# A change to a kernel

A Trainium2 kernel in raw Bass. Each change is traced through the code before it is run; then its result is given, and at the end why.

## The inputs

The reference program's inputs, by name, type and shape:

~~~text
x: float32 [2, 512, 128]
ctx_1024: float32 [2, 77, 128]
L0_xattn_in_proj_w: float32 [384, 128]
L0_xattn_in_proj_b: float32 [384]
L0_xattn_out_w: float32 [128, 128]
L0_xattn_out_b: float32 [128]
L0_xattn_score_w: float32 [1, 128]
L0_xattn_score_b: float32 [1]
L1_xattn_WQ1: float32 [128, 128]
L1_xattn_WK1: float32 [128, 128]
L1_xattn_WV1: float32 [128, 128]
L1_xattn_WQ2: float32 [128, 128]
L1_xattn_WK2: float32 [128, 128]
L1_xattn_WV2: float32 [128, 128]
L1_xattn_W_ff1: float32 [128, 512]
L1_xattn_b_ff1: float32 [512]
L1_xattn_W_ff2: float32 [512, 128]
L1_xattn_b_ff2: float32 [128]
L1_xattn_g1: float32 [128]
L1_xattn_be1: float32 [128]
L1_xattn_g2: float32 [128]
L1_xattn_be2: float32 [128]
L1_xattn_g3: float32 [128]
L1_xattn_be3: float32 [128]
L2_xattn_ln1_g: float32 [128]
L2_xattn_ln1_b: float32 [128]
L2_xattn_sa_wq: float32 [128, 128]
L2_xattn_sa_bq: float32 [128]
L2_xattn_sa_wk: float32 [128, 128]
L2_xattn_sa_bk: float32 [128]
L2_xattn_sa_wv: float32 [128, 128]
L2_xattn_sa_bv: float32 [128]
L2_xattn_sa_wo: float32 [128, 128]
L2_xattn_sa_bo: float32 [128]
L2_xattn_ln2_g: float32 [128]
L2_xattn_ln2_b: float32 [128]
L2_xattn_ca_wq: float32 [128, 128]
L2_xattn_ca_bq: float32 [128]
L2_xattn_ca_wk: float32 [128, 128]
L2_xattn_ca_bk: float32 [128]
L2_xattn_ca_wv: float32 [128, 128]
L2_xattn_ca_bv: float32 [128]
L2_xattn_ca_wo: float32 [128, 128]
L2_xattn_ca_bo: float32 [128]
L2_xattn_ln3_g: float32 [128]
L2_xattn_ln3_b: float32 [128]
L2_xattn_fc1_w: float32 [128, 512]
L2_xattn_fc1_b: float32 [512]
L2_xattn_fc2_w: float32 [512, 128]
L2_xattn_fc2_b: float32 [128]
L3_xattn_ln1_g: float32 [128]
L3_xattn_ln1_b: float32 [128]
L3_xattn_ln2_g: float32 [128]
L3_xattn_ln2_b: float32 [128]
L3_xattn_ln3_g: float32 [128]
L3_xattn_ln3_b: float32 [128]
L3_xattn_a1_wq: float32 [128, 128]
L3_xattn_a1_wk: float32 [128, 128]
L3_xattn_a1_wv: float32 [128, 128]
L3_xattn_a1_wo: float32 [128, 128]
L3_xattn_a1_bo: float32 [128]
L3_xattn_a2_wq: float32 [128, 128]
L3_xattn_a2_wk: float32 [128, 128]
L3_xattn_a2_wv: float32 [128, 128]
L3_xattn_a2_wo: float32 [128, 128]
L3_xattn_a2_bo: float32 [128]
L3_xattn_ff_w1: float32 [128, 1024]
L3_xattn_ff_b1: float32 [1024]
L3_xattn_ff_w2: float32 [512, 128]
L3_xattn_ff_b2: float32 [128]
L3_xattn_d_q1: float32 [1]
L3_xattn_d_k1: float32 [1]
L3_xattn_d_v1: float32 [1]
L3_xattn_d_w1: float32 [1]
L3_xattn_d_q2: float32 [1]
L3_xattn_d_k2: float32 [1]
L3_xattn_d_v2: float32 [1]
L3_xattn_d_w2: float32 [1]
~~~

## The kernel

This version passes the check below. Parts that the changes do not touch are left out, as marked.

~~~python
from contextlib import ExitStack
import numpy as np
import concourse.bass as bass
from concourse import mybir
F32 = mybir.dt.float32
# ... lines 6 to 11 stand in the diff
P = 128
D = 128
B, N, M = 2, 512, 77
H = 16
DH = D // H
QB = N // P
T = B * QB
NT = B * N
U = B * H
TOPK = 10
FF = 512
FC = FF // P
# ... lines 24 to 27 left out
QMAX = 255.0
ZERO_POINT = 128.0
HEAD_SCALE = float(np.float32(DH ** -0.5))
ONE_SCALE = float(np.float32(1.0) / np.sqrt(np.float32(D)))
COLUMNS = [("L0_xattn_in_proj_b", 2), ("L0_xattn_score_w", 1), ("L1_xattn_b_ff1", 4),
# ... lines 33 to 38 left out
NCOL = sum(n for _, n in COLUMNS)
COL = {}
for _name, _n in COLUMNS:
    COL[_name] = sum(m for k, m in COLUMNS[:len(COL)])
ROWS = ["L0_bv", "L0_xattn_out_b", "L2_xattn_ca_bv"]
SPREAD = ["L1_xattn_g1", "L1_xattn_be1", "L1_xattn_g2", "L1_xattn_be2", "L1_xattn_g3", "L1_xattn_be3",
          "L2_xattn_sa_bv", "L1_xattn_b_ff2", "L2_xattn_sa_bo", "L2_xattn_ca_bo", "L2_xattn_fc2_b",
          "L3_xattn_a1_bo", "L3_xattn_a2_bo", "L3_xattn_ff_b2"]
BIAS = {"L1.ff": "L1_xattn_b_ff2", "L2.ca0": "L2_xattn_sa_bo", "L2.co": "L2_xattn_ca_bo", "L2.ff": "L2_xattn_fc2_b",
# ... lines 48 to 70 left out
PAIRS = 2 * B * V * QB
# ... lines 72 to 74 left out
FIRST_STATE_AT, FIRST_PROJECTED_AT, FIRST_TURNED_AT, FIRST_QUERIES_AT, FIRST_SWAPPED_AT = 19, 20, 24, 27, 28
MAX_SLOT = (1, 2, 0, 1, 2, 0, 1, 2) + (2, 0, 0, 1, 2, 0, 1, 2)
SCORE_SLOT = (2, 0, 1, 2, 0, 1, 1, 2) + (2, 0, 1, 2, 0, 1, 2, 0)
# ... lines 78 to 88 stand in the diff
        m = 0
        while m < M:
            block, p = divmod(h * M + m, P)
# ... lines 92 to 94 left out
def rope_tables():
# ... lines 96 to 98 left out
    return np.stack([np.tile(np.concatenate([c, c]), (H, 1)), np.tile(np.concatenate([-s, s]), (H, 1))])
def build(nc, ins, out, stop=99):
    ctx = ExitStack()
    with ctx:
        def sb(name, shape, dt=F32):
            return ctx.enter_context(nc.sbuf_tensor(name, shape, dt))
        sems = {}
        families = {
            "one": (["L1.sa", "L1.ca"], dict(s=T, exp=T, t=T, pt=T, o=T, m=T, x=T)),
            "heads": (["L2.sa", "L2.ca"], dict(sc=0, max=4 * T, maxT=B * V, qs=B * V, s=8 * T, e=8 * T,
                                               pv=4 * T, o=B * V, ot=B * V, out=B * V)),
# ... lines 110 to 124 left out
        def S(name):
            name = shared.get(name, (name, 0))[0]
            if name not in sems:
                sems[name] = ctx.enter_context(nc.semaphore(name.replace(".", "_")))
            return sems[name]
# ... lines 130 to 132 left out
        col_rows = sb("col_rows", [NCOL, P])
        cols = sb("cols", [P, NCOL])
        rows = sb("rows", [1, len(ROWS), D])
# ... lines 136 to 146 left out
        ident, ident16 = sb("ident", [P, P]), sb("ident16", [P, P], BF16)
        swap = sb("swap", [P, P])
# ... lines 149 to 160 left out
        xT = sb("xT", [P, NT])
        xh = sb("xh", [P, T, D])
# ... lines 163 to 167 left out
        hid = e_buf[:, :, :].rearrange("p a (c n) -> p (a c) n", n=NT)
        gel = sb("gel", [P, 2, N])
        st = sb("st", [P, T, 6])
        mv = sb("mv", [P, T, 2])
# ... lines 172 to 178 stand in the diff
        km3 = sb("km3", [P, B, H, M], BF16)
        stats = sb("stats", [P, 8, 16])
        q_stack = sb("q_stack", [P, U * N], BF16)
# ... lines 182 to 184 left out
        cr_pair = sb("cr_pair", [P, 4, H, 2])
        cr_sum, cr_rec = (sb(n, [P, 4, H]) for n in ("cr_sum", "cr_rec"))
# ... lines 187 to 193 stand in the diff
        l0_best = sb("l0_best", [B, 8])
        l0_next = sb("l0_next", [B, 8])
# ... lines 196 to 207 left out
        q_int, k_int = q_stack[:, 0:NT], q_stack[:, NT:2 * NT]
# ... lines 209 to 213 left out
        flat_e = [qk[:, 0:FLAT]]
        flat_e += [e_buf[:, :, :].rearrange("p a n -> p (a n)")[:, i * FLAT:(i + 1) * FLAT] for i in range(2)]
        flat_rows, flat_turned, flat_keys = (
            [a[:, i * FLAT_BLOCKS * P:(i + 1) * FLAT_BLOCKS * P] for a, i in places]
            for places in (((q_stack[:, 10 * NT:], 0), (q_stack[:, 10 * NT:], 1)),
# ... lines 219 to 224 stand in the diff
        neg_max = k_stack[:, 8 * NT:16 * NT].bitcast(F32)
        v_one = sb("v_one", [P, QB, B, H, VW])
        e_ring = [e_buf[:, i // 2, i % 2 * NT:(i % 2 + 1) * NT].rearrange("p (j n) -> p j n", j=2) for i in range(4)]
        e_ring += [t_buf[:, i, :].bitcast(F32).rearrange("p (j n) -> p j n", j=2) for i in range(2)]
        o_sb = v_rows[:, :, :].rearrange("p (k t) d -> p k (t d)", k=2)
        ps = ctx.enter_context(nc.psum_tensor("ps", [P, 8, 512], F32))
        ps_flat = ps[:, :, :].rearrange("p b c -> p (b c)")
        def tile(a, i):
            return a[:, i * P:(i + 1) * P]
        def col(name, k=0):
            return cols[:, COL[name] + k:COL[name] + k + 1]
# ... lines 236 to 239 left out
        def half(a, i):
            return a[:, i * N:(i + 1) * N]
        def half_rows(a, i):
            return a[:, i * QB:(i + 1) * QB, :]
        def turned(n):
            return S(f"L3.turned{n % TURNING}"), 16 * (n // TURNING + 1)
# ... lines 246 to 250 left out
        for layer in ("L1", "L2", "L3"):
# ... lines 252 to 271 left out
        def _(sp):
# ... lines 273 to 284 left out
            sp.dma_start(cos_t[:, :], rope_dram[0]).then_inc(S("rope.loaded"), 16)
            sp.dma_start(sin_t[:, :], rope_dram[1]).then_inc(S("rope.loaded"), 16)
            sp.dma_start(spread[:, :, :].rearrange("p n d -> p (n d)"), ins["spread"].broadcast_to([P, len(SPREAD) * D])
                         ).then_inc(S("spread.loaded"), 16)
            for w1, w2, n1, n2 in ((l1_w1, l1_w2, "L1_xattn_W_ff1", "L1_xattn_W_ff2"),
                                   (l2_w1, l2_w2, "L2_xattn_fc1_w", "L2_xattn_fc2_w"),
                                   (l3_w1, l3_w2, "L3_xattn_ff_w1", "L3_xattn_ff_w2")):
                sp.dma_start(w1[:, :], ins[n1]).then_inc(S("ffw.loaded"), 16)
                sp.dma_start(w2[:, :, :], ins[n2].rearrange("(c p) d -> p c d", p=P)).then_inc(S("ffw.loaded"), 16)
            sp.wait_ge(S("L3.vflat.base"), 1)
            sp.wait_ge(S("ctx.quant"), 2)
# ... lines 296 to 298 left out
            if stop >= 3:
                for n in range(PAIRS):
                    done, value = turned(n)
                    sp.wait_ge(S("ints.rounded"), 2 * (n + 1))
                    if n >= TURNING:
                        sp.wait_ge(S("ints.pt"), n - TURNING + 1)
                    sp.dma_start_transpose(t_turned[n % TURNING].rearrange("p (c q) -> p c q", q=P),
                                           t_rows[n % TURNING].rearrange("p j n -> p (j n)")).then_inc(done, 16)
                for i in range(T):
# ... lines 308 to 314 stand in the diff
                sp.wait_ge(S(final), count(*final.rsplit(".", 1)) + final_each * (k + 1))
                sp.dma_start(half_rows(out_dram, k), half_rows(x, k)).then_inc(S("out.stored"), 16)
            sp.wait_ge(S("out.stored"), 16 * B)
        @block.gpsimd
        def _(pool):
# ... lines 320 to 322 left out
            pool.memset(ident[:, :], 0.0).then_inc(S("const.base"), 1)
            pool.memset(ident16[:, :], 0.0).then_inc(S("const.base"), 1)
            pool.memset(no_weight[:, :], 0.0).then_inc(S("const.base"), 1)
            pool.memset(hide_q[:, :], 0.0).then_inc(S("const.base"), 1)
            pool.memset(head_mask[:, :], 1.0).then_inc(S("const.base"), 1)
            pool.memset(ones_row[:, :], 1.0).then_inc(S("const.base"), 1)
            pool.memset(minus_half[:, :], -0.5).then_inc(S("const.base"), 1)
            for r in range(TOPK):
                pool.memset(ranks[:, r:r + 1], float(r + 1)).then_inc(S("const.base"), 1)
            pool.wait_ge(S("const.base"), 7 + TOPK)
            select(ident[:, :], [[-1, P]], 0, 1, 1.0, ALU.not_equal).then_inc(S("const.made"), 1)
            select(ident16[:, :], [[-1, P]], 0, 1, 1.0, ALU.not_equal).then_inc(S("const.made"), 1)
            select(hide_q[:, :], [[-1, P]], 0, 1, MASKED, ALU.is_ge).then_inc(S("const.made"), 1)
            select(head_mask[:, :], [[-DH, H]], 0, 1, 0.0, ALU.is_ge).then_inc(S("const.made"), 1)
# ... lines 337 to 373 left out
            def add_bias(name, free, k, halves):
                pool.wait_ge(S(free), count(*free.rsplit(".", 1)) + halves)
                bias = spread[:, SPREAD.index(BIAS[name]), :].unsqueeze(1).broadcast_to([P, QB, D])
                pool.tensor_tensor(half_rows(x, k), half_rows(x, k), bias, ALU.add).then_inc(S("add.biased"), 1)
# ... lines 378 to 385 left out
            def value_biases():
                bv = spread[:, SPREAD.index("L2_xattn_sa_bv"), :].rearrange("p (h d) -> p h d", d=DH)
# ... lines 388 to 434 left out
            def shift_pairs():
                def shift(n):
                    c = 2 * (n % 8)
                    pool.wait_ge(S("ints.nm"), n + 1)
                    pool.tensor_scalar(stats[:, 1, c:c + 2], stats[:, 0, c:c + 2], sders[:, 8:9], None, ALU.mult
                                       ).then_inc(S("ints.m"), 1)
                def rounded(n):
                    pool.wait_ge(S("ints.recip"), n // 2 + 1)
                    if n >= TURNING:
                        pool.wait_ge(*turned(n - TURNING))
                    for j in range(2):
                        c = 2 * (n % 8) + j
                        pool.tensor_scalar(t_rows[n % TURNING][:, j, :], e_ring[n % len(e_ring)][:, j, :],
                                          stats[:, 2, c:c + 1], 0.0, ALU.mult, ALU.add).then_inc(S("ints.rounded"), 1)
                for n in range(PAIRS + ROUND_BEHIND):
                    if n < PAIRS:
                        shift(n)
                    if n >= ROUND_BEHIND:
                        rounded(n - ROUND_BEHIND)
                    if n == RSTD_AT:
                        rstds_of("L3.ln2", 0)
# ... lines 456 to 465 stand in the diff
                                       ).then_inc(S("cross.scaled"), 1)
            if stop >= 2:
                diagonals()
                rstds_of("L2.ln2", 1)
                add_bias("L2.co", "L2.ln2.xh", 1, B)
# ... lines 471 to 476 stand in the diff
                for h in range(B):
                    rstds_of("L2.ln3", h)
                    add_bias("L2.ff", "L2.ln3.xh", h, h + 1)
# ... lines 480 to 490 left out
        def _(pe):
            def turn_half(src, ready, k, each=1, bank=None):
                bank = k if bank is None else bank
                pe.wait_ge(S(ready), count(*ready.rsplit(".", 1)) + each * (k + 1))
                for t in range(QB):
                    mm = pe.transpose(ps[:, bank, t * P:(t + 1) * P], src[:, k * QB + t, :], ident[:, :])
                mm.then_inc(S("state.turned"), 1)
# ... lines 498 to 506 left out
            def keep_warm(bank, n, columns):
                for _ in range(n):
                    pe.matmul(ps[:, bank, :], ident16[:, :], columns, start=True, stop=True)
# ... lines 510 to 519 left out
            def single_head():
                def width(i):
                    return (i % QB + 1) * P if i < T else M
                def scores(i):
# ... lines 524 to 526 left out
                    keys = kT[:, b * N:b * N + n] if i < T else kc[:, 1, b * M:(b + 1) * M]
# ... lines 528 to 531 left out
                def turn(i):
# ... lines 533 to 551 left out
                def queries(k):
                    pe.wait_ge(S("state.T"), state("L1.ca", k))
                    project("L1.ca", W["L1_xattn_WQ2"], k, k).then_inc(S("L1.ca.q.mm"), 1)
# ... lines 555 to 568 left out
                zeros = k_stack[:, 8 * NT:8 * NT + N]
# ... lines 570 to 701 left out
            def self_heads(between):
                def scores(m):
# ... lines 704 to 763 left out
            def cross_heads():
                def after(signal, n):
                    pe.wait_ge(S(f"heads.{signal}"), count("L2.ca", signal) + n)
                def maxima(i):
                    at = i // 2 * P
                    for j in range(2):
                        band = 2 * (i % 2) + j
                        r = slice(BAND * band, BAND * (band + 1))
                        mm = pe.matmul(ps[:, 2 * MAX_SLOT[i] + j, 0:V * M], qT[r, at:at + P], km2[r, i // (2 * QB), :, :],
                                       start=True, stop=True)
                    mm.then_inc(S("heads.sc"), 1)
                def shifts(b):
                    head_shifts("L2.ca", 2 * QB * (b + 1), range(b * V, (b + 1) * V), lambda g: g % V)
                def scores(n):
# ... lines 778 to 796 left out
                def turn(g):
# ... lines 798 to 906 left out
            def cross():
                def scores(i):
                    if i >= 2:
                        pe.wait_ge(S("cross.exp"), i - 1)
# ... lines 911 to 913 left out
                    mm.then_inc(S("cross.s"), 1)
                def turned_maxima(i):
                    pe.wait_ge(S("cross.parts"), i + 1)
                    pe.matmul(ps[0:2 * H, 3 * (i % 2) + 2, MAX_AT:MAX_AT + P], max_parts[:, i % 4, :], ident16[:, :],
                              start=True, stop=True).then_inc(S("cross.mt"), 1)
                    again(i, (0, 1))
                def again(i, groups):
                    for g in groups:
                        h0, n = CROSS_GROUPS[g]
                        pe.matmul(ps[:, 3 * (i % 2) + g, 0:n * M], tile(q_int, i), km3[:, i // QB, h0:h0 + n, :],
                                  start=True, stop=False)
                def subtract(i):
                    pe.wait_ge(S("cross.mtsb"), i + 1)
                    again(i, (2,))
                    for g, (h0, n) in enumerate(CROSS_GROUPS):
                        mm = pe.matmul(ps[:, 3 * (i % 2) + g, 0:n * M], max_turned[:, i % 2, :],
                                       over_keys[:, h0:h0 + n, :], start=False, stop=True)
# ... lines 931 to 940 stand in the diff
                    pe.wait_ge(S("cross.q"), 1)
                    pe.wait_ge(S("ints.exp"), 2 * PAIRS)
                    pe.wait_ge(S("L3.over"), 1)
                    for i in range(2):
                        scores(i)
# ... lines 946 to 964 stand in the diff
                            keep_warm(0, 2, half(q_int, 0))
                        if i == T + 2:
                            keep_warm(0, 8, half(q_int, 0))
                        if i == T + 3:
                            keep_warm(0, 6, half(q_int, 0))
                        if i == T + 4:
                            keep_warm(0, 4, half(q_int, 0))
                        if i >= FLAT_VALUES_BEHIND:
# ... lines 973 to 979 stand in the diff
                            keep_warm(0, 5, half(q_int, 0))
                            project_half("L3.co", W["L3_xattn_a2_wo"], 0, 6)
                return first, turned_maxima, subtract, rest
            def queries(k, bank):
                pe.wait_ge(S("state.T"), state("L3.ca", k))
                project("L3.ca", W["L3_xattn_a2_wq"], k, bank).then_inc(S("L3.ca.q.mm"), 1)
            pe.wait_ge(S("const.made"), 7)
            pe.wait_ge(S("x.loaded"), 16)
            for k in range(B):
                for t in range(QB):
# ... lines 990 to 999 stand in the diff
            mm.then_inc(S("cols.turned"), 1)
            pe.wait_ge(S("inproj.loaded"), 32)
# ... lines 1002 to 1012 stand in the diff
            pe.wait_ge(S("ctxw.loaded"), 16)
# ... lines 1014 to 1021 stand in the diff
                    mm = pe.matmul(o, ctxT[:, b * M:(b + 1) * M], wv, start=True, stop=bv is None)
# ... lines 1023 to 1032 stand in the diff
            zeros = k_stack[:, 8 * NT:8 * NT + N]
            pe.wait_ge(S("heads.base"), 1)
            keep_warm(3, 2, zeros)
            pe.wait_ge(S("L0.rank"), 1)
# ... lines 1037 to 1043 stand in the diff
                    mm = pe.matmul(ps[:, 3, b * TOPK:(b + 1) * TOPK], x[:, b * QB + t, :], onehot[:, b, t, :],
                                   start=(t == 0), stop=(t == QB - 1))
            mm.then_inc(S("L0.picked"), 1)
# ... lines 1047 to 1049 left out
                mm.then_inc(S("L0.onehotT.mm"), 1)
            pe.wait_ge(S("L0.kept"), 1)
            keep_warm(2, 2, zeros)
# ... lines 1053 to 1060 stand in the diff
            for b in range(B):
                for c in range(2):
                    mm = pe.matmul(ps[0:80, 7, (2 * b + c) * M:(2 * b + c + 1) * M],
                                   l0_qblk[:, b, c * 80:(c + 1) * 80], kc[:, 0, b * M:(b + 1) * M],
# ... lines 1065 to 1075 stand in the diff
                mm = pe.matmul(ps[:, 4, b * 160:(b + 1) * 160], vc[:, 0, b, :], l0_pt[:, b * 160:(b + 1) * 160],
                               start=True, stop=True)
            mm.then_inc(S("L0.oT.mm"), 1)
# ... lines 1079 to 1087 left out
            pe.wait_ge(S("ctx.rope"), 1)
# ... lines 1089 to 1113 left out
            if stop >= 2:
# ... lines 1115 to 1132 left out
                head_shifts("L2.sa", 4 * T, range(V, B * V), lambda g: g)
                pe.wait_ge(S("L2.sa.ones"), V)
                pe.wait_ge(S("L2.sa.v"), B)
# ... lines 1136 to 1148 stand in the diff
                for k in range(B):
                    turn_half(xh, "L3.ln1.xh", k)
                    qkv("L3.sa", W["L3_xattn_a1_wq"], W["L3_xattn_a1_wk"], W["L3_xattn_a1_wv"], k)
# ... lines 1152 to 1157 left out
                def int_scores(n):
                    pair, b, v, qb = pair_of(n)
                    pe.wait_ge(S("L3.ints"), 2 * (b + 1))
# ... lines 1161 to 1163 left out
                    if n >= 3:
                        pe.wait_ge(S("ints.exp"), 2 * (n - 2))
# ... lines 1166 to 1169 left out
                    mm.then_inc(S("ints.s"), 1)
                def int_outputs(n):
# ... lines 1172 to 1187 left out
                    mm.then_inc(S("ints.pv"), 1)
                first, turned_maxima, subtract, rest = cross()
                for n in range(PAIRS + VALUES_BEHIND):
# ... lines 1191 to 1205 left out
                    if n == CROSS_AT + 1:
                        turned_maxima(0)
                    if n == CROSS_AT + 2:
# ... lines 1209 to 1215 stand in the diff
                project_half("L3.co", W["L3_xattn_a2_wo"], 1, 5)
                gated_feed_forward("L3.ff", l3_w1, l3_w2)
        @block.scalar
        def _(act):
            def copy(o, i, sem):
                act.activation(o, i, ACT.Copy).then_inc(S(sem), 1)
            def state_out(name, g=None, b=None, halves=range(B), bank=None):
                for k in halves:
                    act.wait_ge(S("state.turned"), turnings(name, k))
                    turned_at = k if bank is None else bank
                    if g is None:
                        copy(half(xT, k), ps[:, turned_at, :], "state.T")
                    else:
                        act.activation(half(xT, k), ps[:, turned_at, :], ACT.Identity, scale=g, bias=b
                                       ).then_inc(S("state.T"), 1)
            def project_out(dst, mm, bank, sem, bias=None, halves=range(B)):
                for k in halves:
# ... lines 1233 to 1235 left out
                    else:
                        act.activation(half(dst, k), ps[:, bank + k, :], ACT.Identity, bias=bias).then_inc(S(sem), 1)
            def single_head():
                def width(i):
                    return (i % QB + 1) * P if i < T else M
                def exps(i):
# ... lines 1242 to 1245 left out
                    act.activation(e_buf[:, i % 2, 0:width(i)], ps[:, 2 + i % 2, 0:width(i)], ACT.Exp,
                                   bias=stats[:, 1, at:at + 1], scale=ONE_SCALE, accum_out=stats[:, 2, at:at + 1]
# ... lines 1248 to 1254 left out
                def queries(k):
                    project_out(qT, "L1.ca.q.mm", 0, "L1.ca.q", None, [k])
# ... lines 1257 to 1304 left out
            def cross_exps():
                state_out("L2.ca0", halves=[1], bank=7)
                for n in range(2 * B * V):
                    act.wait_ge(S("heads.s"), count("L2.ca", "s") + n + 1)
                    if n < len(e_ring):
                        act.wait_ge(S("heads.pv"), count("L2.sa", "pv") + 4 * T)
                    else:
                        act.wait_ge(S("heads.pv"), count("L2.ca", "pv") + (n - len(e_ring)) // 2 + 1)
# ... lines 1313 to 1322 left out
            def cross():
                def rounded(i):
# ... lines 1325 to 1331 stand in the diff
                    copy(max_turned[:, i % 2, :], ps[0:2 * H, 3 * (i % 2) + 2, MAX_AT:MAX_AT + P], "cross.mtsb")
                def exps(i):
                    act.wait_ge(S("cross.sub"), i + 1)
                    if i >= len(flat_e):
                        act.wait_ge(S("cross.rounded"), i - len(flat_e) + 1)
# ... lines 1337 to 1339 left out
                    ins.then_inc(S("cross.exp"), 1)
                maxima_out(0)
# ... lines 1342 to 1355 stand in the diff
                        cross_out(0)
                    rounded(i - FLAT_ROUND_BEHIND)
                cross_out(1)
            def cross_out(b):
                act.wait_ge(S("cross.pv"), QB * (b + 1))
                act.activation(half(xT, b), ps[:, 6 + b, :], ACT.Identity, scale=sders[:, 11:12]).then_inc(S("state.T"), 1)
            def outputs_out(b):
                act.wait_ge(S("ints.pv"), PAIRS // B * (b + 1))
                act.activation(half(xT, b), ps[:, 7 - b, :], ACT.Identity, scale=sders[:, 10:11]).then_inc(S("state.T"), 1)
            for k in range(B):
                act.wait_ge(S("L0.turned"), k + 1)
                copy(half(xT, k), ps[:, k, :], "L0.xT")
# ... lines 1368 to 1376 stand in the diff
                else:
                    act.activation(kc[:, layer, :], src, ACT.Identity, bias=bias).then_inc(S("ctx.k"), 1)
                if layer == 2:
                    act.wait_ge(S("L0.flags"), 1)
                    copy(l0_flags, l0_sc, "L0.flags.sb")
                    act.wait_ge(S("heads.base"), 3)
                    copy(vc2[:, :, :, 0:DH], values.rearrange("p (b h d) -> p b h d", b=B, d=DH), "ctx.v")
                else:
                    copy(vc[:, layer, :, :].rearrange("p b d -> p (b d)"), values, "ctx.v")
# ... lines 1386 to 1397 stand in the diff
            for b in range(B):
                copy(l0_ao[:, b, :], ps[0:TOPK, 7 - 2 * b, 0:D], "L0.ao")
# ... lines 1400 to 1406 left out
            if stop >= 2:
# ... lines 1408 to 1417 left out
                for v in range(V):
                    act.activation(k1[:, v, :], kT[:, :], ACT.Identity, scale=band_mask[:, v:v + 1],
                                   bias=band_one[:, v:v + 1]).then_inc(S("L2.sa.ones"), 1)
# ... lines 1421 to 1428 left out
            if stop >= 3:
                state_out("L3.sa", col("L3_xattn_ln1_g"), col("L3_xattn_ln1_b"))
                for n in range(PAIRS):
# ... lines 1432 to 1434 left out
                    for j in range(2):
                        c = 2 * (n % 8) + j
                        act.activation(e_ring[n % len(e_ring)][:, j, :], ps[:, 2 * (n % 3) + j, :], ACT.Exp,
                                       bias=stats[:, 1, c:c + 1], scale=sders[:, 8:9],
# ... lines 1439 to 1445 left out
                for n in range(B * FC):
# ... lines 1447 to 1452 left out
                    act.activation(gel[:, n % 2, :], ps[:, HIDDEN[2 * (n % 2) + 1], :], ACT.Gelu,
                                   bias=col("L3_xattn_ff_b1", FC + c)).then_inc(S("L3.ff.gel"), 1)
        @block.vector
        def _(dve):
            own = [0]
            def then(ins):
                own[0] += 1
                ins.then_inc(S("dve.own"), 1)
                dve.wait_ge(S("dve.own"), own[0])
# ... lines 1462 to 1469 left out
            def normal(name, k, to=None):
                dve.wait_ge(S("ln.rstd"), ln_turn(name, k))
                for t in range(k * QB, (k + 1) * QB):
                    ins = dve.tensor_scalar(xh[:, t, :], x[:, t, :], mv[:, t, 0:1], rstd[:, t:t + 1],
                                            ALU.subtract, ALU.mult)
                ins.then_inc(S(f"{name}.xh"), 1)
                if to is not None:
                    dve.wait_ge(S(f"{name}.xh"), count(name, "xh") + k + 1)
                    dve.tensor_tensor(half_rows(x, k), half_rows(xh, k),
                                      spread[:, to, :].unsqueeze(1).broadcast_to([P, QB, D]), ALU.mult
                                      ).then_inc(S(f"{name}.scaled"), 1)
# ... lines 1481 to 1494 left out
            def cross_queries(k, bank):
                dve.wait_ge(S("L3.ca.q.mm"), k + 1)
                quantise(half(q_int, k), ps[:, bank, :], half(ta, k), sders[:, DQ2:DQ2 + 1]).then_inc(S("L3.ca.q"), 1)
# ... lines 1498 to 1503 left out
            def single_head():
                def width(i):
                    return (i % QB + 1) * P if i < T else M
                def maxima(i):
                    at = i % T
                    dve.wait_ge(S("one.s"), i + 1)
                    then(dve.tensor_reduce(stats[:, 0, at:at + 1], ps[:, 2 + i % 2, 0:width(i)], AX, ALU.max,
                                           negate=True))
                    dve.tensor_scalar(stats[:, 1, at:at + 1], stats[:, 0, at:at + 1], ONE_SCALE, None, ALU.mult
                                      ).then_inc(S("one.m"), 1)
# ... lines 1514 to 1610 left out
            def cross_heads():
                def maxima(i):
                    dve.wait_ge(S("heads.sc"), count("L2.ca", "sc") + i + 1)
                    at = i // 2 * V * P + spare_row(0)
                    c = P + spare_row(1) - spare_row(0)
                    j = 2 * (i % 2) * BAND
                    nm = neg_max[:, at:at + V * c].rearrange("p (v c) -> p v c", c=c)[:, :, j:j + BAND + 1:BAND]
                    s = ps[:, 2 * MAX_SLOT[i]:2 * MAX_SLOT[i] + 2, 0:V * M].rearrange("p j (v m) -> p v j m", v=V)
                    dve.tensor_reduce(nm, s, AX, ALU.max, negate=True).then_inc(S("heads.max"), 1)
# ... lines 1620 to 1674 left out
                normal("L2.ln3", 1)
            def cross():
                def by_head(a):
# ... lines 1678 to 1724 stand in the diff
            dve.tensor_reduce(band_mask[:, :], head_mask[:, :].rearrange("p (j v) -> p v j", v=V), AX, ALU.add
                              ).then_inc(S("bands.made"), 1)
            for v in range(V):
                ins = dve.tensor_reduce(band_one[:, v:v + 1],
                                        ident[:, :].rearrange("p (j c) -> p j c", c=BAND)[:, :, spare_row(v)],
                                        AX, ALU.add)
# ... lines 1731 to 1742 stand in the diff
                dve.scalar_tensor_tensor(sders[:, 8 + k:9 + k], sc(4 * k), HEAD_SCALE, sc(4 * k + 1),
                                         ALU.mult, ALU.mult)
                ins = dve.tensor_tensor(sders[:, 10 + k:11 + k], sc(4 * k + 2), sc(4 * k + 3), ALU.mult)
            then(ins)
            dve.wait_ge(S("L0.scores"), 1)
# ... lines 1748 to 1758 left out
            for b in range(B):
                r = ps[:, 4, 0:QB * B].rearrange("p (t b) -> p t b", b=B)[:, :, b]
                ins = dve.tensor_tensor(onehot[:, b, :, :], r.unsqueeze(2).broadcast_to([P, QB, TOPK]),
# ... lines 1762 to 1771 left out
            then(dve.tensor_scalar(l0_q[:, :], ps[:, 4, 64:64 + B * TOPK], col("L0_xattn_in_proj_b"), None, ALU.add))
            for b in range(B):
                ins = dve.tensor_tensor(
# ... lines 1775 to 1800 left out
            for b in range(B):
                ins = dve.tensor_tensor(l0_od[:, b, :, :],
# ... lines 1803 to 1844 left out
            if stop >= 2:
                def fill_maxima(n):
# ... lines 1847 to 1849 left out
                    for qb in FILLS[f]:
# ... lines 1851 to 1853 left out
                        dve.tensor_reduce(nm, ps[:, FILL_BANK[n]:FILL_BANK[n] + 4, c:c + (qb + 1) * P], AX, ALU.max,
                                          negate=True).then_inc(S("heads.max"), 1)
# ... lines 1856 to 1872 left out
            if stop >= 3:
# ... lines 1874 to 1926 left out
                def maxima(n):
                    c = 2 * (n % 8)
                    dve.wait_ge(S("ints.s"), n + 1)
                    dve.tensor_reduce(stats[:, 0, c:c + 2], ps[:, 2 * (n % 3):2 * (n % 3) + 2, :], AX, ALU.max,
                                      negate=True).then_inc(S("ints.nm"), 1)
# ... lines 1932 to 1936 left out
                def keys(n):
                    dve.wait_ge(*turned(n))
                    if n >= len(t_keys):
                        dve.wait_ge(S("ints.pv"), n - len(t_keys) + 1)
                    dve.tensor_scalar(t_keys[n % len(t_keys)], t_turned[n % TURNING], QMAX, None, ALU.min
                                      ).then_inc(S("ints.pt"), 1)
# ... lines 1943 to 1990 left out
def kernel(**inputs):
# ... lines 1992 to 1996 left out
    rows = [a["L0_xattn_in_proj_b"][2 * P:3 * P]] + [a[name] for name in ROWS[1:]]
# ... lines 1998 to 2005 left out
    arrays, ins = {}, {}
    for name, value in given.items():
        arrays[f"in_{name}"] = value
        ins[name] = nc.dram_tensor(f"in_{name}", value.shape, mybir.dt.from_np(value.dtype),
# ... lines 2010 to 2014 left out
~~~

## The check

Each version is built for the chip and then run in the instruction-level simulator with its race detector on. The run must end, and the outputs must be finite and agree with the reference within bounds. A version can fail by a data race, a semaphore race, a deadlock, NaN or inf, wrong values, a read of memory that it has not written, or a refusal by the build. The simulator fills memory that was never written with NaN and refuses most reads of bytes that still belong to an earlier tile.

## Change 1, to the kernel above

~~~diff
--- before.py
+++ after.py
@@ -6,6 +6,7 @@
 BF16 = mybir.dt.bfloat16
 F16 = mybir.dt.float16
 I16 = mybir.dt.int16
+U8 = mybir.dt.uint8
 ALU = mybir.AluOpType
 ACT = mybir.ActivationFunctionType
 AX = mybir.AxisListType.X
@@ -78,11 +79,14 @@
 HIDDEN_1, OUTPUTS_1 = (2, 3, 4, 5), 6
 HIDDEN_2, OUTPUTS_2 = (2, 3, 0, 1), 4
 WARM_FROM = PAIRS - 4
+CTX_BANK, CTX_ORDER = (0, 6, 7, 2), (1, 2, 0, 3)
 CROSS_GROUPS = [(0, 6), (6, 6), (12, 4)]
 FLAT = H * M
 FLAT_BLOCKS = -(-FLAT // P)
 FLAT_SUMS_BEHIND, FLAT_ROUND_BEHIND, FLAT_KEYS_BEHIND, FLAT_VALUES_BEHIND = 2, 2, 4, 5
 MAX_AT = 320
+BYTE_BASE = 1024.0
+TWO_HIGH = float(np.array([0x64006400], np.uint32).view(np.float32)[0])
 STOP = 3
 def flat_pieces():
     for h in range(H):
@@ -172,7 +176,7 @@
         rstd = sb("rstd", [P, T])
         kc = sb("kc", [P, 4, B * M])
         vc = sb("vc", [M, 4, B, D])
-        vc3 = sb("vc3", [M, B, D], BF16)
+        vc3 = sb("vc3", [M, B, D], F16)
         km2 = sb("km2", [P, B, V, M])
         k12 = sb("k12", [P, B, V, M])
         vc2 = sb("vc2", [M, B, H, VW])
@@ -187,7 +191,7 @@
         max_parts = sb("max_parts", [P, 4, 2 * H], BF16)
         max_turned = sb("max_turned", [2 * H, 2, P], BF16)
         over_keys = kc[0:2 * H, :, :].rearrange("p l m -> p (l m)").bitcast(BF16).rearrange("p (h m) -> p h m", m=M)
-        v_flat = sb("v_flat", [P, B, FLAT_BLOCKS, D], BF16)
+        v_flat = sb("v_flat", [P, B, FLAT_BLOCKS, D], F16)
         z3 = sb("z3", [P, 3])
         l0_sc, l0_left, l0_zero, tokrank = (e_buf[0:B, 0, k * N:(k + 1) * N] for k in range(4))
         l0_flags = t_buf[0:B, 0, 0:N]
@@ -219,6 +223,11 @@
                            ((q_stack[:, 10 * NT:], 2), (q_stack[:, 10 * NT:], 3), (k_stack[:, (2 * TURNING + 4) * NT:], 0)),
                            ((k_stack, 0), (k_stack, 1), (k_stack, 2))))
         flat_rows, flat_turned = ([a.bitcast(I16) for a in t] for t in (flat_rows, flat_turned))
+        flat_turned += [a.bitcast(I16) for a in flat_keys]
+        flat_keys = [a.bitcast(F16) for a in flat_turned]
+        minus_base = sb("minus_base", [M, P], F16)
+        def low_bytes(a):
+            return a.bitcast(U8).rearrange("p (n two) -> p n two", two=2)[:, :, 0]
         km = q_stack[:, 0:8 * NT].bitcast(F32).rearrange("p (v n) -> p v n", v=V)
         k1 = q_stack[:, 8 * NT:16 * NT].bitcast(F32).rearrange("p (v n) -> p v n", v=V)
         q_shift = k_stack[:, 0:8 * NT].bitcast(F32).rearrange("p (b v n) -> p b v n", b=B, v=V)
@@ -308,7 +317,9 @@
                     done, value = turned(PAIRS + i)
                     sp.wait_ge(S("cross.rounded"), i + 1)
                     if i >= len(flat_turned):
-                        sp.wait_ge(S("cross.keys"), i - len(flat_turned) + 1)
+                        sp.wait_ge(S("cross.pv"), i - len(flat_turned) + 1)
+                    if i == 3:
+                        sp.wait_ge(S("ints.pv"), PAIRS)
                     sp.dma_start_transpose(flat_turned[i % len(flat_turned)].rearrange("p (c q) -> p c q", q=P),
                                            flat_rows[i % len(flat_rows)]).then_inc(done, 16)
             for k in range(B):
@@ -456,10 +467,11 @@
             def flat_scaled():
                 for i in range(T):
                     if i == 1:
+                        add_bias("L3.co", "L3.ln2.xh", 0, 1)
                         rstds_of("L3.ln2", 1)
-                    if i == 5:
-                        for h in range(B):
-                            add_bias("L3.co", "L3.ln2.xh", h, B)
+                    if i == 2:
+                        pool.wait_ge(S("cross.q"), B)
+                        add_bias("L3.co", "L3.ln2.xh", 1, B)
                     e = flat_e[i % len(flat_e)].rearrange("p (h m) -> p h m", m=M)
                     pool.wait_ge(S("cross.recip"), i + 1)
                     pool.tensor_tensor(e, e, cr_rec[:, i % 4, :].unsqueeze(2).broadcast_to([P, H, M]), ALU.mult
@@ -471,6 +483,9 @@
                 if stop >= 3:
                     pool.wait_ge(S("heads.pv"), count("L2.sa", "pv") + 4 * T)
                     pool.memset(v_band[:, :, :, :, :], 0.0).then_inc(S("L3.v.base"), 1)
+                    for rows in flat_rows:
+                        pool.memset(rows.bitcast(F32), TWO_HIGH).then_inc(S("L3.flat.high"), 1)
+                    pool.memset(minus_base[:, :], -BYTE_BASE).then_inc(S("L3.minus"), 1)
                     hi, rest = (ident[0:2 * H, k * H:(k + 1) * H].unsqueeze(2).broadcast_to([2 * H, H, M])
                                 for k in range(2))
                     pool.tensor_tensor(over_keys, hi, rest, ALU.add).then_inc(S("L3.over"), 1)
@@ -931,10 +946,12 @@
                     mm.then_inc(S("cross.sub"), 1)
                 def outputs(i):
                     b, t = divmod(i, QB)
-                    pe.wait_ge(S("cross.keys"), i + 1)
+                    pe.wait_ge(*turned(PAIRS + i))
+                    pe.wait_ge(S("L3.minus"), 1)
+                    pe.matmul(ps[:, 6 + b, t * P:(t + 1) * P], vc3[:, b, :], minus_base[:, :], start=True, stop=False)
                     for c in range(FLAT_BLOCKS):
                         mm = pe.matmul(ps[:, 6 + b, t * P:(t + 1) * P], v_flat[:, b, c, :],
-                                       tile(flat_keys[i % len(flat_keys)], c), start=(c == 0),
+                                       tile(flat_keys[i % len(flat_keys)], c), start=False,
                                        stop=(c == FLAT_BLOCKS - 1))
                     mm.then_inc(S("cross.pv"), 1)
                 def first():
@@ -946,19 +963,21 @@
                 def rest():
                     pe.wait_ge(S("L3.vflat"), 16 * len(list(flat_pieces())))
                     for i in range(2, T + FLAT_VALUES_BEHIND):
+                        if i == QB - 1:
+                            turn_half(xh, "L3.ln2.xh", 1, bank=7)
                         if i == QB:
-                            queries(1, 7)
                             subtract(i - 1)
-                            keep_warm(6, 4, half(q_int, 0))
+                            keep_warm(6, 2, half(q_int, 0))
                             pe.wait_ge(S("cross.q"), B)
                         if i < T:
                             scores(i)
-                        if 2 < i <= T and i != QB:
+                        if i == QB - 1:
+                            turned_maxima(2)
+                            queries(1, 7)
+                        if i <= T and i != QB:
                             subtract(i - 1)
                         if i == 2:
-                            keep_warm(6, 11, half(q_int, 0))
-                        if i == QB - 1:
-                            turn_half(xh, "L3.ln2.xh", 1, bank=7)
+                            keep_warm(6, 5, half(q_int, 0))
                         if i == QB:
                             keep_warm(6, 7, half(q_int, 0))
                         if i == T + 1:
@@ -973,7 +992,7 @@
                             outputs(i - FLAT_VALUES_BEHIND)
                         if QB < i < T:
                             keep_warm(7, 3, half(q_int, 0))
-                        if i < T:
+                        if 2 < i < T:
                             turned_maxima(i)
                         if i == T:
                             pe.wait_ge(S("cross.exp"), T - 1)
@@ -990,10 +1009,15 @@
                     mm = pe.transpose(ps[:, k, t * P:(t + 1) * P], x[:, k * QB + t, :], ident[:, :])
                 mm.then_inc(S("L0.turned"), 1)
             pe.wait_ge(S("cols.loaded"), 16)
-            pe.transpose(ps[:, 2, 0:NCOL], col_rows[:, :], ident[0:NCOL, 0:NCOL]).then_inc(S("cols.turned"), 1)
+            pe.transpose(ps[:, 5, 0:NCOL], col_rows[:, :], ident[0:NCOL, 0:NCOL]).then_inc(S("cols.turned"), 1)
             pe.wait_ge(S("scalars.loaded"), 16)
             pe.matmul(ps[:, 2, 64:73], ones_row[:, :], scalar_row[:, :], start=True, stop=True
                       ).then_inc(S("cols.turned"), 1)
+            pe.wait_ge(S("L0.z3"), 1)
+            pe.wait_ge(S("L0.xT"), B)
+            for b in range(B):
+                mm = pe.matmul(ps[0:2, 4, :], z3[:, 1 - b:3 - b], half(xT, b), start=(b == 0), stop=(b == 1))
+            mm.then_inc(S("L0.scores"), 1)
             pe.wait_ge(S("ctx.loaded"), 16)
             for b in range(B):
                 mm = pe.transpose(ps[:, 2, 128 + b * M:128 + (b + 1) * M], ctx_rows[:, b, :], ident[0:M, 0:M])
@@ -1002,11 +1026,6 @@
             for k in range(4):
                 mm = pe.transpose(ps[:, 3, k * P:(k + 1) * P], in_proj[:, k, :], ident[:, :])
             mm.then_inc(S("wT.turned"), 1)
-            pe.wait_ge(S("L0.z3"), 1)
-            pe.wait_ge(S("L0.xT"), B)
-            for b in range(B):
-                mm = pe.matmul(ps[0:2, 4, :], z3[:, 1 - b:3 - b], half(xT, b), start=(b == 0), stop=(b == 1))
-            mm.then_inc(S("L0.scores"), 1)
             pe.wait_ge(S("wT.made"), 1)
             pe.wait_ge(S("ctxT.made"), 1)
             pe.wait_ge(S("rows.loaded"), 16)
@@ -1014,8 +1033,9 @@
             ctx_w = [(wT[:, 1, :], wT[:, 2, :], "L0_bv"), (W["L1_xattn_WK2"], W["L1_xattn_WV2"], None),
                      (W["L2_xattn_ca_wk"], W["L2_xattn_ca_wv"], "L2_xattn_ca_bv"),
                      (W["L3_xattn_a2_wk"], W["L3_xattn_a2_wv"], None)]
-            for layer, (wk, wv, bv) in enumerate(ctx_w):
-                bank = (5, 6, 7, 0)[layer]
+            def context(layer):
+                wk, wv, bv = ctx_w[layer]
+                bank = CTX_BANK[layer]
                 pe.matmul(ps[:, bank, 0:B * M], wk, ctxT[:, :], start=True, stop=True)
                 for b in range(B):
                     o = ps[0:M, bank, 160 + b * D:160 + (b + 1) * D]
@@ -1023,10 +1043,9 @@
                     if bv is not None:
                         mm = pe.matmul(o, ones_row[:, 0:M], row(bv), start=False, stop=True)
                 mm.then_inc(S("ctx.mm"), 1)
-            pe.wait_ge(S("ctx.k"), 3)
-            pe.matmul(ps[:, 1, 0:B * M], swap[:, :], kc[:, 2, :], start=True, stop=True).then_inc(S("ctx.swapped"), 1)
+            for layer in CTX_ORDER[:3]:
+                context(layer)
             pe.wait_ge(S("L0.flags.sb"), 1)
-            pe.wait_ge(S("ctx.v"), 1)
             for b in range(B):
                 pe.matmul(ps[:, (2, 5)[b], :], ident16[0:B, b:b + 1].broadcast_to([B, P]), l0_flags, start=True, stop=True
                           ).then_inc(S("L0.taken"), 1)
@@ -1037,7 +1056,8 @@
             for t in range(QB):
                 mm = pe.transpose(ps[:, 4, t * B:(t + 1) * B], tokrank[:, t * P:(t + 1) * P], ident[0:2, 0:2])
             mm.then_inc(S("L0.rankT"), 1)
-            keep_warm(3, 2, zeros)
+            pe.wait_ge(S("ctx.k"), 3)
+            pe.matmul(ps[:, 1, 0:B * M], swap[:, :], kc[:, 2, :], start=True, stop=True).then_inc(S("ctx.swapped"), 1)
             pe.wait_ge(S("L0.onehot"), 1)
             for b in range(B):
                 for t in range(QB):
@@ -1053,8 +1073,7 @@
             pe.wait_ge(S("L0.picked.sb"), 1)
             pe.matmul(ps[:, 4, 64:64 + B * TOPK], wT[:, 0, :], l0_xs[:, :], start=True, stop=True
                       ).then_inc(S("L0.q.mm"), 1)
-            pe.wait_ge(S("ctx.k"), 4)
-            pe.wait_ge(S("ctx.v"), 4)
+            pe.wait_ge(S("ctx.v"), 3)
             turn_picked(0)
             keep_warm(2, 1, zeros)
             pe.wait_ge(S("L0.qblk"), 1)
@@ -1065,11 +1084,13 @@
                                    start=True, stop=True)
             mm.then_inc(S("L0.s"), 1)
             turn_picked(1)
-            keep_warm(2, 10, zeros)
+            context(CTX_ORDER[3])
+            keep_warm(3, 5, zeros)
             pe.wait_ge(S("L0.p"), 1)
             for n in range(4):
                 mm = pe.transpose(ps[0:M, 3, n * 80:(n + 1) * 80], l0_p[:, n, :], ident[0:80, 0:80])
             mm.then_inc(S("L0.t"), 1)
+            pe.wait_ge(S("ctx.v"), 4)
             keep_warm(2, 2, zeros)
             pe.wait_ge(S("L0.pt"), 1)
             for b in range(B):
@@ -1136,13 +1157,17 @@
                 first_maxima, rest, last_turn, second_outputs = cross_heads()
                 self_heads(first_maxima)
                 rest()
+                spare_columns = q_stack[:, 6 * NT:6 * NT + N]
+                pe.wait_ge(S("L3.v.base"), 1)
                 pe.wait_ge(S("heads.e"), count("L2.ca", "e") + 2 * B * V)
                 hidden_blocks("L2.ff", l2_w1, HIDDEN_2, range(2))
                 last_turn()
                 hidden_blocks("L2.ff", l2_w1, HIDDEN_2, range(2, FC))
                 second_outputs()
                 out_rows("L2.ff", l2_w2, 0, OUTPUTS_2)
+                keep_warm(5, 3, spare_columns)
                 turn_half(xh, "L2.ln3.xh", 1, bank=7)
+                keep_warm(5, 3, spare_columns)
                 hidden_blocks("L2.ff", l2_w1, HIDDEN_2, range(FC, B * FC))
                 out_rows("L2.ff", l2_w2, 1, OUTPUTS_2)
             if stop >= 3:
@@ -1209,7 +1234,6 @@
                         subtract(0)
                     if n == CROSS_AT + 4:
                         turned_maxima(1)
-                subtract(1)
                 project_half("L3.ca0", W["L3_xattn_a1_wo"], 1, 7)
                 rest()
                 turn_half(xh, "L3.ln3.xh", 0)
@@ -1325,7 +1349,8 @@
                     act.wait_ge(S("cross.scaled"), i + 1)
                     if i >= len(flat_rows):
                         act.wait_ge(*turned(PAIRS + i - len(flat_rows)))
-                    act.activation(flat_rows[i % len(flat_rows)][:, 0:FLAT], flat_e[i % len(flat_e)], ACT.Identity,
+                    act.wait_ge(S("L3.flat.high"), len(flat_rows))
+                    act.activation(low_bytes(flat_rows[i % len(flat_rows)][:, 0:FLAT]), flat_e[i % len(flat_e)], ACT.Identity,
                                    scale=sders[:, DW2:DW2 + 1]).then_inc(S("cross.rounded"), 1)
                 def maxima_out(i):
                     act.wait_ge(S("cross.mt"), i + 1)
@@ -1342,14 +1367,13 @@
                 exps(0)
                 maxima_out(1)
                 outputs_out(1)
+                rounded(0)
                 exps(1)
-                rounded(0)
+                state_out("L3.ca", col("L3_xattn_ln2_g"), col("L3_xattn_ln2_b"), [1], 7)
                 maxima_out(2)
                 for i in range(3, T + FLAT_ROUND_BEHIND):
                     if i <= T:
                         exps(i - 1)
-                    if i == QB - 1:
-                        state_out("L3.ca", col("L3_xattn_ln2_g"), col("L3_xattn_ln2_b"), [1], 7)
                     if i < T:
                         maxima_out(i)
                     if i == T:
@@ -1368,9 +1392,11 @@
             act.wait_ge(S("wT.turned"), 1)
             copy(wT[:, :, :].rearrange("p t d -> p (t d)"), ps[:, 3, :], "wT.made")
             act.wait_ge(S("cols.made"), 1)
-            for layer, bias in enumerate((col("L0_xattn_in_proj_b", 1), None, col("L2_xattn_ca_bk"), None)):
-                act.wait_ge(S("ctx.mm"), layer + 1)
-                bank = (5, 6, 7, 0)[layer]
+            def context_out(turn):
+                layer = CTX_ORDER[turn]
+                bias = (col("L0_xattn_in_proj_b", 1), None, col("L2_xattn_ca_bk"), None)[layer]
+                act.wait_ge(S("ctx.mm"), turn + 1)
+                bank = CTX_BANK[layer]
                 src, values = ps[:, bank, 0:B * M], ps[0:M, bank, 160:160 + B * D]
                 if bias is None:
                     copy(kc[:, layer, :], src, "ctx.k")
@@ -1386,12 +1412,15 @@
             def picked_out(b):
                 act.wait_ge(S("L0.onehotT.mm"), b + 1)
                 copy(onehotT[:, b, :, :].rearrange("p t n -> p (t n)"), ps[0:TOPK, (6, 0)[b], :], "L0.onehotT")
+            for turn in range(3):
+                context_out(turn)
             act.wait_ge(S("L0.picked"), 1)
             copy(l0_xs[:, :], ps[:, 3, 0:B * TOPK], "L0.picked.sb")
             picked_out(0)
             act.wait_ge(S("L0.sub"), 1)
             act.activation(l0_p, l0_p, ACT.Exp, scale=HEAD_SCALE).then_inc(S("L0.exp"), 1)
             picked_out(1)
+            context_out(3)
             act.wait_ge(S("L0.t"), 1)
             copy(l0_pt, ps[0:M, 3, 0:B * 160], "L0.pt")
             act.wait_ge(S("L0.ao.mm"), 1)
@@ -1678,47 +1707,44 @@
                     return a.rearrange("p (h m) -> p h m", m=M)
                 def banks_of(i):
                     return [by_head(ps[:, 3 * (i % 2) + g, 0:n * M]) for g, (_, n) in enumerate(CROSS_GROUPS)]
-                def maxima(i):
+                def largest(i):
+                    dve.wait_ge(S("cross.s"), i + 1)
+                    for s, (h0, n) in zip(banks_of(i), CROSS_GROUPS):
+                        ins = dve.tensor_reduce(cr_pair[:, i % 4, h0:h0 + n, 0], s, AX, ALU.max, negate=True)
+                    then(ins)
+                def parts(i):
                     pair = cr_pair[:, i % 4, :, :]
                     m, less = (pair[:, :, k] for k in range(2))
                     first, second = (max_parts[:, i % 4, k * H:(k + 1) * H] for k in range(2))
-                    dve.wait_ge(S("cross.s"), i + 1)
-                    for s, (h0, n) in zip(banks_of(i), CROSS_GROUPS):
-                        ins = dve.tensor_reduce(m[:, h0:h0 + n], s, AX, ALU.max, negate=True)
-                    then(ins)
                     with nc.allow_low_precision(reason="the two parts of an integer of 17 bits"):
                         then(dve.tensor_reduce(first, m.unsqueeze(2), AX, ALU.max))
                         then(dve.tensor_reduce(less, first.unsqueeze(2), AX, ALU.max, negate=True))
                         dve.tensor_reduce(second, pair, AX, ALU.add).then_inc(S("cross.parts"), 1)
+                def maxima(i):
+                    largest(i)
+                    parts(i)
                 def recips(i):
                     dve.wait_ge(S("cross.exp"), i + 1)
                     then(dve.tensor_reduce(cr_sum[:, i % 4, :], by_head(flat_e[i % len(flat_e)]), AX, ALU.add))
                     dve.reciprocal(cr_rec[:, i % 4, :], cr_sum[:, i % 4, :]).then_inc(S("cross.recip"), 1)
-                def keys(i):
-                    dve.wait_ge(*turned(PAIRS + i))
-                    if i >= len(flat_keys):
-                        dve.wait_ge(S("cross.pv"), i - len(flat_keys) + 1)
-                    dve.tensor_scalar(flat_keys[i % len(flat_keys)], flat_turned[i % len(flat_turned)], QMAX, None,
-                                      ALU.min).then_inc(S("cross.keys"), 1)
                 def rest():
-                    for i in range(2, T + FLAT_KEYS_BEHIND):
+                    for i in range(2, T + FLAT_SUMS_BEHIND):
                         if i == 2:
                             add_to_x("L3.ca0", 6, [1])
                             moments("L3.ln2", 1, "L3.ca0.x", 1)
+                            largest(2)
+                            normal("L3.ln2", 1)
+                            parts(2)
+                        if i == QB:
+                            cross_queries(1, 7)
                         if 2 < i < T + FLAT_SUMS_BEHIND:
                             recips(i - FLAT_SUMS_BEHIND)
-                        if i == QB:
-                            cross_queries(1, 7)
-                        if i < T:
+                        if 2 < i < T:
                             maxima(i)
-                        if i == 2:
-                            normal("L3.ln2", 1)
                         if i == T + 1:
                             add_to_x("L3.co", 6, [0])
                             stats_of("L3.co.x", 0, range(QB))
                             means_of(0)
-                        if i >= FLAT_KEYS_BEHIND:
-                            keys(i - FLAT_KEYS_BEHIND)
                     normal("L3.ln3", 0)
                 return maxima, recips, rest
             dve.wait_ge(S("const.made"), 7)
@@ -1731,12 +1757,13 @@
             ins.then_inc(S("bands.made"), 1)
             dve.memset(z3[:, :], 0.0)
             then(dve.memset(l0_zero, 0.0))
+            dve.wait_ge(S("cols.turned"), 1)
+            dve.tensor_copy(z3[:, 1:2], ps[:, 5, COL["L0_xattn_score_w"]:COL["L0_xattn_score_w"] + 1]).then_inc(S("L0.z3"), 1)
             dve.wait_ge(S("cols.turned"), 3)
-            dve.tensor_copy(cols[:, :], ps[:, 2, 0:NCOL]).then_inc(S("cols.made"), 1)
+            dve.tensor_copy(cols[:, :], ps[:, 5, 0:NCOL]).then_inc(S("cols.made"), 1)
             then(dve.tensor_copy(scalars[:, :], ps[:, 2, 64:73]))
             dve.tensor_copy(ctxT[:, :], ps[:, 2, 128:128 + B * M]).then_inc(S("ctxT.made"), 1)
             dve.wait_ge(S("cols.made"), 1)
-            dve.tensor_copy(z3[:, 1:2], col("L0_xattn_score_w")).then_inc(S("L0.z3"), 1)
             dve.tensor_scalar(bq_scaled[:, :], col("L2_xattn_sa_bq"), HEAD_SCALE, None, ALU.mult)
             dve.reciprocal(sders[:, 0:8], scalars[:, 0:8])
             for k in range(2):
~~~

### Trace

1. The hunks in order.
 - `U8`, `CTX_BANK`, `CTX_ORDER`, `BYTE_BASE` and `TWO_HIGH` are new constants.
 - `vc3` and `v_flat` go from BF16 to F16.
 - `flat_turned` gains the three `flat_keys` places. `flat_keys` becomes an F16 view of it. `minus_base` [M, P] F16 and `low_bytes` are new.
 - SP: reuse of a turned slot waits on `cross.pv`, and i == 3 waits on `ints.pv`.
 - Pool: the `L3.co` biases move, and `flat_rows` and `minus_base` get memsets.
 - PE `outputs`: waits on the transpose and adds a correcting matmul. `rest`: `subtract(1)`, turn 1, queries and `turned_maxima(2)` move.
 - PE start: columns go to bank 5, the L0 scores come earlier, and contexts run in order 1, 2, 0, 3 in banks 6, 7, 0, 2. Warmers change.
 - PE L2: warmers write bank 5 from `spare_columns`.
 - ACT: byte output, `rounded(0)` earlier, `state_out` earlier, `context_out`.
 - DVE: `largest`/`parts` are split, `keys` is removed, `z3` is copied from PSUM.

2. Is the arithmetic the same? Each int16 word starts as 0x6400, which is 1024 in fp16, where the spacing is 1. With low byte b the word is 1024 + b. `outputs` sums `v_flat * (1024 + b)`. A row h*M+m of `v_flat` should carry only head h's columns, so the excess is 1024 times the sum over m of v. The added matmul gives `vc3[:, b, :]` (77 rows) times -1024, exactly that. With |v| up to 128, 77*1279*128 is about 12.6 million, below 2^24, so the fp32 sums stay exact. Such integers are exact in F16.

3. Is the padding safe? FLAT is 16*77 = 1232 and FLAT_BLOCKS is 10, so 48 words are padding. `pool.memset(rows.bitcast(F32), TWO_HIGH)` fills 640 fp32 words, that is all 1280 halves, so padding is the finite 1024. It multiplies the base of `v_flat`, which `L3.vflat.base` marks; its memset line is left out.

4. Is the byte write legal? `low_bytes` turns [P, 1232] int16 into [P, 2464] bytes and takes every second one. The input `flat_e` has 1232 values. The output is SBUF, so the narrow PSUM write rule is not involved. A value that rounds above 255 must saturate, since the old `min` with `QMAX` is gone. The Trainium skill does not say how the float to uint8 conversion treats 256; this stays a small risk.

5. Does anything destroy the high bytes? `flat_rows` are q_stack columns 10240 to 12800. `k1` covers 8NT to 16NT, and its score readers are finished by `heads.pv` of L2.sa, awaited before the memsets. ACT waits `L3.flat.high` >= 2, with two increments in the loop. Afterwards `rounded` writes only low bytes, so slots 0 and 1 stay valid on reuse. Lines placing `v_band` are left out; printed names give no writer of those columns between.

6. The turned slots. `flat_turned` has 6 entries: 12800 to 15360 in q_stack, one high in k_stack, then k_stack 0 to 3840. For i = 3, 4, 5 the last ones are taken over from the integer pair stage. `sp.wait_ge(S("ints.pv"), PAIRS)` closes their readers: pv follows the keys, which follow the transposes. At i = 6 SP waits `cross.pv` >= 1, the last reader of slot 0. At i = 7 it waits for 2. Both correct.

7. Can the turned semaphores mix? Transpose i needs `rounded(i)`, which from i = 2 waits on transpose i-2. Transpose 0 needs `rounded(0)`, issued behind `outputs_out(1)`, which waits for all `ints.pv`. PE waits the full 16-step value before reading, so no partial count is used.

8. The accumulate bits. The correcting matmul has `start=True` and all ten blocks have `start=False`. It clears bits of the whole bank, but earlier t groups in that bank are finished, and their data stay. This matches the skill page on PSUM: `first_mm` clears bits, not data.

9. Cross loop, entry. PE runs `turned_maxima(1)` in the pair loop and, after the loop, `project_half("L3.ca0", ..., 1, 7)`, which needs ACT `outputs_out(1)`. ACT order is `exps(0)`, `maxima_out(1)`, `outputs_out(1)`, `rounded(0)`. None needs `subtract(1)`. `rounded(0)` needs Pool's first scale, which needs `recips(0)`; its call is in omitted lines, since `rest` starts at `recips(1)` both before and after.

10. i = 2. PE runs `scores(2)` (needs exp 1), `subtract(1)`, then warms bank 6, whose reader `outputs_out(1)` is done. DVE adds bank 7 to x, does moments, `largest(2)`, `normal`, `parts(2)`. `normal` needs Pool's `rstds_of("L3.ln2", 1)`, which follows only scale 0 and a bias on half 0 whose `xh` exists. No cycle.

11. i = 3. PE `turn_half` needs that `xh`; bank 7 was read by `add_to_x` before it. ACT, past `exps(1)`, runs `state_out`. PE runs `scores(3)` (exp 2), `turned_maxima(2)` (parts 3), `queries(1, 7)` (state.T), `subtract(2)` (ACT `maxima_out(2)`), `turned_maxima(3)`. DVE runs `recips(1)` and `maxima(3)`. All producers precede.

12. i = 4. PE `subtract(3)` needs mtsb 4; ACT gives it after `exps(2)` and before `rounded(1)`. PE then waits `cross.q` = 2. DVE starts its i = 4 with `cross_queries(1, 7)`. Pool at its i = 2 waits for the same count, and DVE does that before `recips(2)`. Does Pool's stall hold ACT? Only `rounded(2)` needs scale 2, behind `exps(3)` and `maxima_out(4)`. No cycle. Bank 7 warmers at i = 5 to 7 follow that wait, and `outputs(4)` comes at i = 9.

13. Tail. DVE ends at i = 9 with `recips(7)`, then `add_to_x("L3.co", 6, [0])`. PE no longer needs DVE for keys, so this cannot block it. ACT `cross_out(0)` waits `cross.pv` 4, produced with transposes only. Closed.

14. Start. DVE waits `cols.turned` 1 and copies one column of bank 5 to `z3`; PE meanwhile writes bank 2 only. PE waits `L0.z3` and `L0.xT`; ACT makes `xT` first. DVE then waits for 3, met by the ctx transposes. Bank 5 is next written by flags, after `ctxT.made`, which follows the column copy.

15. Contexts. The three in banks 6, 7, 0 find bank 0 read by `xT`. ACT turn 1 is layer 2 and waits `L0.flags`, which DVE derives from already issued scores. `ctx.k` 3 covers layers 0, 1, 2 for the swap and for `kc[:, 0]`. `ctx.v` 3 frees banks 6 and 0 for `turn_picked` and 7 for the L0 scores. `context(3)` takes bank 2, and warmers move to bank 3 until `ctx.v` 4. ACT reaches `context_out(3)` behind `picked_out(1)`, which PE has served. Omitted waits for a single early layer cannot be judged.

16. L2 warmers. Bank 5 is `OUTPUTS_2` + 1 if `out_rows` adds the half; PE rewrites it in order. Whether DVE still reads bank 5 is in omitted lines. `spare_columns` are guarded by `L3.v.base`, which suggests they lie in `v_band`; that line is left out.

17. `for rows in flat_rows` makes `rows` local to the Pool body. No printed Pool line reads the outer `rows`; the bias rows are used through `row(...)` on PE. `minus_base` costs 256 bytes per partition.

18. No printed line yields a fault. The riskiest new accesses are the transposes into k_stack 0 to 3840, closed by `sp.wait_ge(S("ints.pv"), PAIRS)`, and the byte writes, closed by `L3.flat.high`. Residual doubt is the uint8 conversion and the bank 5 warmers. A pass is forecast.

Verdict before the run: it passes the check (chance of passing: 77 in 100).

### Result

The version passed the check. It also gave the right result on a Trainium2 chip.

## Why change 1 passed

A near version failed with a data race:

~~~text
PsumBankConflict: PSUM bank conflict (core 0): DVE READ(ps) and the earlier PE WRITE(ps) both use PSUM bank 2, partitions 0-31, and nothing orders them: the earlier instruction is PE instruction #10 and engine DVE is only synchronized with PE instructions through #9.
Prior Instruction I-1043 :  PE Matmult wait:S[scalars_loaded]>=16 out=[dt.float32@ps_set+1088:[[4096, 128], [1, 9]]] in=[dt.float32@scalar_row_set:[[9, 1], [1, 9]], dt.float32@ones_row_set:[[128, 1], [1, 128]]] start_tensor_calc=True stop_tensor_calc=True tile_size=(32, 128) tile_position=(0, 0)  update:S[cols_turned]++1
[cut]
~~~

From that version to this one:

~~~diff
--- before.py
+++ after.py
@@ -1010,5 +1010,5 @@
                 mm.then_inc(S("L0.turned"), 1)
             pe.wait_ge(S("cols.loaded"), 16)
-            pe.transpose(ps[:, 2, 0:NCOL], col_rows[:, :], ident[0:NCOL, 0:NCOL]).then_inc(S("cols.turned"), 1)
+            pe.transpose(ps[:, 5, 0:NCOL], col_rows[:, :], ident[0:NCOL, 0:NCOL]).then_inc(S("cols.turned"), 1)
             pe.wait_ge(S("scalars.loaded"), 16)
             pe.matmul(ps[:, 2, 64:73], ones_row[:, :], scalar_row[:, :], start=True, stop=True
@@ -1166,7 +1166,7 @@
                 second_outputs()
                 out_rows("L2.ff", l2_w2, 0, OUTPUTS_2)
-                keep_warm(6, 3, spare_columns)
+                keep_warm(5, 3, spare_columns)
                 turn_half(xh, "L2.ln3.xh", 1, bank=7)
-                keep_warm(6, 3, spare_columns)
+                keep_warm(5, 3, spare_columns)
                 hidden_blocks("L2.ff", l2_w1, HIDDEN_2, range(FC, B * FC))
                 out_rows("L2.ff", l2_w2, 1, OUTPUTS_2)
@@ -1759,7 +1759,7 @@
             then(dve.memset(l0_zero, 0.0))
             dve.wait_ge(S("cols.turned"), 1)
-            dve.tensor_copy(z3[:, 1:2], ps[:, 2, COL["L0_xattn_score_w"]:COL["L0_xattn_score_w"] + 1]).then_inc(S("L0.z3"), 1)
+            dve.tensor_copy(z3[:, 1:2], ps[:, 5, COL["L0_xattn_score_w"]:COL["L0_xattn_score_w"] + 1]).then_inc(S("L0.z3"), 1)
             dve.wait_ge(S("cols.turned"), 3)
-            dve.tensor_copy(cols[:, :], ps[:, 2, 0:NCOL]).then_inc(S("cols.made"), 1)
+            dve.tensor_copy(cols[:, :], ps[:, 5, 0:NCOL]).then_inc(S("cols.made"), 1)
             then(dve.tensor_copy(scalars[:, :], ps[:, 2, 64:73]))
             dve.tensor_copy(ctxT[:, :], ps[:, 2, 128:128 + B * M]).then_inc(S("ctxT.made"), 1)
~~~

The easiest place to break is the early read of the score column. The change lets DVE copy it after the first `cols.turned` increment, while PE issues the scalar matmul into `ps[:, 2, 64:73]`, held back only by `scalars.loaded`. In this version the transpose writes `ps[:, 5, 0:NCOL]`, and `dve.tensor_copy(z3[:, 1:2], ps[:, 5, ...])` reads bank 5, so the two engines use different banks. PE then waits for `L0.z3` and `L0.xT` before the scores. Bank 2 is read only after `cols.turned` reaches 3, which follows the context transposes. Bank 5 is next written by the flag matmuls, after PE's wait on `ctxT.made`, which DVE signals behind its copy to `cols`.

The near version had transpose and copy in bank 2. Its message gives PE instruction #10 writing `ps_set+1088`, which is 2*512 + 64, bank 2 column 64, with DVE synchronized only through #9. The DVE read is not printed; it is likely the `z3` copy, since the wait for 1 covers only the transpose. Different columns do not help: the message judges by bank and partitions, and the Trainium skill's PSUM page says that two engines in one bank and quadrant at the same time collide even at disjoint columns.

The trace in hindsight. Step 14 decided it, with "PE meanwhile writes bank 2 only", though it did not name the shared bank as the danger. Step 13 is false in "`cross.pv` 4, produced with transposes only": `outputs` also waits on `L3.minus`, and `rest` waits on `L3.vflat` first; neither makes a cycle. The pass settles, for the check's inputs, the uint8 conversion doubt of step 4 and the bank 5 warmers of step 16; the chip run gave the right result too. Step 16 rested on left-out lines and a guess about `out_rows` and `v_band`; steps 3, 5 and 15 also leaned on unprinted lines. The near version had those warmers in bank 6, but its message does not concern them, so that bank choice is not run in isolation.

To carry over. When a wait is lowered so that one engine reads a PSUM result earlier, check every later write the producer may already issue into the same bank and quadrant, disjoint columns included.
